# A change to a kernel

A Trainium2 kernel in Tile. Each change is traced through the code before it is run; then its result is given, and at the end why.

## The inputs

From the reference program:

~~~python
kernel_name = 'mk_seq_postln_d4_jaxref_r8_78e143'
~~~

The reference program's inputs, by name, type and shape:

~~~text
L0_attn_x: float32 [1, 1024, 256]
L0_attn_Wq: float32 [256, 2048]
L0_attn_Wk: float32 [256, 512]
L0_attn_Wv: float32 [256, 512]
L0_attn_Wo: float32 [2048, 256]
L0_attn_lam: float32 [16]
L0_ffn_Wr: float32 [256, 8]
L0_ffn_Wg: float32 [8, 256, 256]
L0_ffn_Wu: float32 [8, 256, 256]
L0_ffn_Wd: float32 [8, 256, 256]
L1_attn_Wq: float32 [256, 2048]
L1_attn_bq: float32 [2048]
L1_attn_Wk: float32 [256, 2048]
L1_attn_bk: float32 [2048]
L1_attn_Wv: float32 [256, 2048]
L1_attn_bv: float32 [2048]
L1_attn_Wo: float32 [2048, 256]
L1_attn_bo: float32 [256]
L1_ffn_w_gate_up: float32 [2048, 256]
L1_ffn_w_proj: float32 [256, 1024]
L2_attn_W_qkv: float32 [768, 256]
L2_attn_W_proj: float32 [256, 256]
L2_ffn_gate_W_packed: int32 [2048, 128]
L2_ffn_gate_scales: float32 [2048, 8]
L2_ffn_up_W_packed: int32 [2048, 128]
L2_ffn_up_scales: float32 [2048, 8]
L2_ffn_down_W_packed: int32 [256, 1024]
L2_ffn_down_scales: float32 [256, 64]
L3_attn_Wq: float32 [2048, 256]
L3_attn_Wk: float32 [512, 256]
L3_attn_Wv: float32 [512, 256]
L3_attn_Wo: float32 [256, 2048]
L3_attn_q_scale: float32 [128]
L3_attn_k_scale: float32 [128]
L3_ffn_router_w: float32 [64, 256]
L3_ffn_gate_up_proj: float32 [64, 128, 256]
L3_ffn_down_proj: float32 [64, 256, 64]
L3_ffn_shared_gate_w: float32 [64, 256]
L3_ffn_shared_up_w: float32 [64, 256]
L3_ffn_shared_down_w: float32 [256, 64]
L3_ffn_shared_expert_gate_w: float32 [1, 256]
~~~

## The kernel

This version passes the check below. Parts that the changes do not touch are left out, as marked.

~~~python
import math
from contextlib import ExitStack, contextmanager
import ml_dtypes
import numpy as np
import concourse.bass as bass
import concourse.tile as tile
from concourse import mybir
# ... lines 8 to 13 stand in the diff
AF = mybir.ActivationFunctionType
ALU = mybir.AluOpType
AX = mybir.AxisListType
P = 128
T = 1024
NT = T // P
D = 256
NC = D // P
HALF = 512
PAD = 64
NEG = -1e30
LN_EPS = 1e-5
class Kit:
    def __init__(self, ctx, tc):
        self.tc, self.nc = tc, tc.nc
        self.count = 0
        sizes = {
            "const": 1, "state": 1, "w": 10, "st": 16,
        }
# ... lines 33 to 48 stand in the diff
            for n, b in sizes.items():
                self.pools[n] = ctx.enter_context(
                    self.tc.tile_pool(name=f"{n}_{self.count}", bufs=b, reuse_waits="tile")
                )
            for n, b in (("wide", wide), ("bank", 8 - 2 * wide)):
                self.pools[n] = ctx.enter_context(
                    self.tc.tile_pool(
                        name=f"{n}_{self.count}", bufs=b, space=bass.MemoryType.PSUM,
                        reuse_waits="tile",
                    )
                )
            yield
    def tile(self, pool, shape, dtype=F32, tag=None, bufs=None):
        self.count += 1
        tag = tag or pool
        return self.pools[pool].tile(
            list(shape), dtype, tag=tag, name=f"{tag}_{self.count}", bufs=bufs
        )
    def wide(self):
        return self.tile("wide", [P, 2 * HALF])
    def bank(self):
        return self.tile("bank", [P, HALF])
# ... lines 71 to 76 stand in the diff
        def const(tag, shape, dtype=F32):
            return self.tile("const", shape, dtype, tag)
        self.ident = const("ident", [P, P])
        make_identity(nc, self.ident)
        self.causal = const("causal", [P, P])
        make_causal_mask(nc, self.causal, mask_val=NEG)
        self.ones = const("ones", [P, 1])
        nc.gpsimd.memset(self.ones, 1.0)
# ... lines 85 to 88 left out
        iota = const("iota_i", [P, 8], I32)
# ... lines 90 to 97 left out
        self.xT = self.tile("state", [P, NC, PAD + T], tag="xT")
        nc.gpsimd.memset(self.xT[:, :, :PAD], 0.0)
# ... lines 100 to 102 left out
    def xcols(self, c, lo, n):
        return self.xT[:, c, PAD + lo : PAD + lo + n]
    def project(self, out, weight, lo, n):
        for c in range(NC):
            self.nc.tensor.matmul(
                out, lhsT=weight(c), rhs=self.xcols(c, lo, n), start=c == 0, stop=c == NC - 1
            )
    def project_rows(self, out, weight, lo, n=P):
        for c in range(NC):
# ... lines 112 to 118 stand in the diff
                for i in range(2):
                    at = (c * 2 + i) * P
                    cols = slice(c, D, 2) if split else slice(c * P, (c + 1) * P)
# ... lines 122 to 131 stand in the diff
            tiles = range(4 * half, 4 * half + 4)
            stats = self.tile("st", [P, 4, 2])
            for t in tiles:
                six = self.tile("st", [P, 6])
                nc.vector.bn_stats(six, self.x[:, t, :])
                nc.vector.bn_aggr(stats[:, t % 4, :], six)
            rstd = self.rsqrt(stats[:, :, 1], 4, LN_EPS)
            for t in tiles:
                nc.vector.tensor_scalar(
                    self.x[:, t, :], self.x[:, t, :], stats[:, t % 4, 0:1],
                    rstd[:, t % 4 : t % 4 + 1], ALU.subtract, ALU.mult,
                )
    def rsqrt(self, v, n, eps, scale=1.0, tag=None):
        r = self.tile("st", [P, n], tag=tag, bufs=tag and 4)
# ... lines 146 to 148 left out
    def add_rows(self, t, y):
        self.nc.vector.tensor_tensor(self.x[:, t, :], y, self.x[:, t, :], ALU.add)
    def exp_scores(self, scores, n, scale=None):
        nc = self.nc
        nc.vector.tensor_tensor(
            scores[:, n - P : n], scores[:, n - P : n], self.causal, ALU.add
        )
        st = self.tile("st", [P, 3])
        top, total, low = (st[:, i : i + 1] for i in range(3))
        nc.vector.tensor_reduce(top, scores[:, :n], axis=AX.X, op=ALU.max, negate=True)
        if scale is not None:
            nc.vector.tensor_tensor(low, top, scale, ALU.mult)
            top = low
        probs = self.tile("p4", [P, 2 * HALF])
        nc.scalar.activation(
            probs[:, :n], scores[:, :n], AF.Exp, bias=top,
            scale=1.0 if scale is None else scale, accum_out=total,
        )
        return probs, total
    def norm_probs(self, probs, n, total):
        self.nc.vector.reciprocal(total, total)
        self.nc.gpsimd.tensor_scalar(probs[:, :n], probs[:, :n], total, 1.0, ALU.mult, ALU.mult)
    def transpose_probs(self, probs, blocks, pts, slot):
        for lo in range(0, blocks, 4):
            n = min(4, blocks - lo)
            ps = self.bank()
            for i in range(n):
                self.nc.tensor.transpose(
                    ps[:, i * P : (i + 1) * P],
                    probs[:, (lo + i) * P : (lo + i + 1) * P], self.ident,
                )
            self.nc.scalar.copy(
                pts[lo // 4][:, :n, slot * P : (slot + 1) * P],
                ps[:, : n * P].rearrange("p (b q) -> p b q", b=n),
            )
    def scores(self, query, key, n):
        s = self.wide()
        for lo in range(0, n, HALF):
            m = min(HALF, n - lo)
            self.nc.tensor.matmul(
                s[:, lo : lo + m], lhsT=query, rhs=key(lo, m), start=True, stop=True
            )
        return s
    def ffn(self, chunks, count, hidden, beside=iter(())):
        nc = self.nc
        acc = [self.wide() for _ in range(NC)]
        for i, (size, gate, up, down, more) in enumerate(chunks):
            for half in range(2):
                g, u = self.bank()[:size], self.bank()[:size]
                self.project(g, gate, half * HALF, HALF)
                self.project(u, up, half * HALF, HALF)
                h = hidden(g, u, half, more)
                next(beside, None)
                for m in range(NC):
                    nc.tensor.matmul(
                        acc[m][:, half * HALF : (half + 1) * HALF],
                        lhsT=down[:, m * P : (m + 1) * P], rhs=h,
                        start=i == 0, stop=i == count - 1,
                    )
        return acc
    def add_ffn(self, acc, scale=None):
        nc = self.nc
        yT = []
        for m in range(NC):
            y = self.tile("p4", [P, T])
            for half in range(2):
                cols = slice(half * HALF, (half + 1) * HALF)
                (nc.scalar.copy if half else nc.vector.tensor_copy)(y[:, cols], acc[m][:, cols])
            yT.append(y)
        for t in range(NT):
            ps = self.bank()[:, :D]
            for m in range(NC):
                nc.tensor.transpose(
                    ps[:, m * P : (m + 1) * P], yT[m][:, t * P : (t + 1) * P], self.ident
                )
            if scale is None:
                self.add_rows(t, ps)
            else:
                nc.vector.scalar_tensor_tensor(
                    self.x[:, t, :], ps, scale[:, t : t + 1], self.x[:, t, :],
                    ALU.mult, ALU.add,
                )
    def transpose_comb(self, parts, n):
        combT = self.tile("w", [3 * n, T], BF16)
        for half in range(2):
# ... lines 234 to 249 left out
    def selector(self, n):
        t = self.tile("st", [3 * n, n], BF16, tag=f"select{n}", bufs=1)
        for i in range(3):
            cols = self.ident[: 3 * n, i * n : (i + 1) * n]
# ... lines 254 to 258 left out
class Pipe:
    def __init__(self, k):
        self.k, self.first, self.second, self.rest, self.queued = k, None, None, [], []
# ... lines 262 to 265 left out
    def advance(self, new=None):
# ... lines 267 to 272 left out
        if self.second:
            probs, n, _, pts_, slot_ = self.second
            k.transpose_probs(probs, n // P, pts_, slot_)
        self.second = self.first
        self.first = None
# ... lines 278 to 289 left out
def window_masks(k):
# ... lines 291 to 293 left out
    for h in range(2):
        rows = slice(h * 64, h * 64 + 64)
        nc.gpsimd.memset(mask, 0.0)
        for first in range(2):
# ... lines 298 to 309 left out
    for h in (0, 64):
        rows = slice(h, h + 64)
# ... lines 312 to 315 left out
def attn0(k, a):
# ... lines 317 to 325 left out
    def load(g):
        cols = slice(g * 512, (g + 1) * 512)
# ... lines 328 to 348 left out
    def rotated(weight, half, first, second, scale):
        parts = []
# ... lines 351 to 368 left out
    def operands(g, half):
# ... lines 370 to 373 left out
        cols = slice(PAD + half * HALF, PAD + (half + 1) * HALF)
# ... lines 375 to 387 left out
        ps = k.bank()
# ... lines 389 to 399 left out
    with k.in_order():
        for _ in operands(*runs[0]):
# ... lines 402 to 404 left out
        for i in range(len(units) + 3):
# ... lines 406 to 412 left out
            if i < len(units):
                g, t = units[i]
                if t % 4 == 0:
                    for _ in ahead:
                        pass
                    at = i // 4 + 1
# ... lines 419 to 434 left out
def attn0_probs(k, t, g, queries, keys, lam):
    nc = k.nc
    sc = k.wide()
    for r in range(2):
        rows = slice(r * 64, r * 64 + 64)
# ... lines 440 to 446 left out
    for f in range(2):
        for b in range(2):
            for r in range(2):
                rows = slice(r * 64, r * 64 + 64)
# ... lines 451 to 457 left out
    top, total = st[:, 0, :], st[:, 1, :]
# ... lines 459 to 462 left out
    for r in range(2):
        for f in range(2):
            for b in range(2):
                at = r * 4 + f * 2 + b
                nc.scalar.activation(
                    e[:, r, f, b, :], sc[:, r, f, b, :], AF.Exp, bias=top[:, at : at + 1],
                    accum_out=total[:, at : at + 1],
                )
    yield
    by = total.rearrange("p (r f b) -> p r f b", r=2, f=2)
# ... lines 473 to 475 left out
    nc.vector.tensor_tensor(
        factor, factor, lam[:, g, :].unsqueeze(2).to_broadcast([P, 2, 2]), ALU.mult
    )
    diff = k.tile("diff", [P, 2, 2, P])
    for r in range(2):
        for b in range(2):
            nc.vector.scalar_tensor_tensor(
                diff[:, r, b, :], e[:, r, 1, b, :], factor[:, r, b : b + 1], e[:, r, 0, b, :],
                ALU.mult, ALU.add,
# ... lines 485 to 488 left out
    yield
    nc.vector.scalar_tensor_tensor(norm, by[:, :, 0, :], 1e-6, sums, ALU.mult, ALU.add)
# ... lines 491 to 493 left out
    nc.gpsimd.tensor_tensor(four, four, norm.unsqueeze(2).to_broadcast([P, 4, P]), ALU.mult)
    yield four
def attn0_values(k, t, g, four, values, wo):
    nc = k.nc
    ps = k.bank()
# ... lines 499 to 501 left out
    nc.scalar.copy(pt.rearrange("p r b n -> p (r b n)"), ps)
    yield
    out = k.bank()
# ... lines 505 to 511 left out
    nc.scalar.copy(
        oT.rearrange("p h b n -> p b h n"), out.rearrange("p (b h n) -> p b h n", b=2, n=64)
    )
    yield
    y = k.bank()[:, :D]
    for i in range(4):
        nc.tensor.matmul(
            y, lhsT=oT[:, i % 2 * 2 + i // 2].rearrange("p b n -> p (b n)"), rhs=wo[:, i, :],
            start=i == 0, stop=i == 3,
        )
    k.add_rows(t, y)
def project_heads(k, b, oT, wo):
    y = k.bank()[:, :D]
    for h in range(4):
        k.nc.tensor.matmul(
# ... lines 527 to 534 stand in the diff
        k.project_rows(ps[:, t, :], lambda c: wr[:, c, :], t * P)
    logits, top, comb, other = (
        t.rearrange("p (t e) -> p t e", t=NT)
        for t in (k.tile("st", [P, NT * 8], tag="route", bufs=6) for _ in range(4))
    )
    nc.vector.tensor_copy(logits, ps)
    which = k.tile("st", [P, NT * 8], U32, tag="route", bufs=6)
    which = which.rearrange("p (t e) -> p t e", t=NT)
# ... lines 543 to 545 left out
    st = k.tile("st", [P, 4, NT], tag="route", bufs=6)
    p1, p2, i1, i2 = (st[:, i, :] for i in range(4))
    nc.vector.tensor_tensor(p2, top[:, :, 1], top[:, :, 0], ALU.subtract)
    nc.scalar.activation(p2, p2, AF.Exp)
    nc.vector.tensor_scalar(p1, p2, 1.0, None, ALU.add)
# ... lines 551 to 554 left out
    shape = [P, NT, 8]
    for out, index, prob in ((comb, i1, p1), (other, i2, p2)):
        nc.vector.tensor_tensor(
            out, k.iota8.unsqueeze(1).to_broadcast(shape),
            index.unsqueeze(2).to_broadcast(shape), ALU.is_equal,
        )
        nc.vector.tensor_tensor(out, out, prob.unsqueeze(2).to_broadcast(shape), ALU.mult)
    nc.vector.tensor_tensor(comb, comb, other, ALU.add)
    parts = k.tile("t2", [P, NT, 3, 8])
    k.split3([parts[:, :, i, :] for i in range(3)], comb, [P, NT, 8])
    combT = k.transpose_comb(parts, 8)
    select = k.selector(8)
    def chunks():
        wd = None
        for e in range(8):
            gu = k.tile("w", [P, 2, NC, 256])
            for i, n in enumerate(("L0_ffn_Wg", "L0_ffn_Wu")):
                nc.sync.dma_start(out=gu[:, i], in_=a[n][e].rearrange("(c p) f -> p c f", p=P))
            if e % 2 == 0:
                rows = a["L0_ffn_Wd"][e : e + 2]
                wd = k.weights([P, 4, D], rows.rearrange("e (i p) h -> p (e i) h", p=P))
            for i in range(2):
                cols = slice(i * P, (i + 1) * P)
                yield (
                    P, lambda c, w=gu, s=cols: w[:, 0, c, s], lambda c, w=gu, s=cols: w[:, 1, c, s],
                    wd[:, (e % 2) * 2 + i, :], e,
                )
    def hidden(g, u, half, e):
        by = spread(k, select[:, e : e + 1].to_broadcast([24, P]), combT, half)
        s, h = k.tile("t2", [P, HALF]), k.tile("t2", [P, HALF])
        nc.scalar.activation(s, g, AF.Silu)
# ... lines 586 to 592 stand in the diff
        by, lhsT=select, rhs=combT[:, half * HALF : (half + 1) * HALF], start=True, stop=True
    )
    return by
def attn1(k, a):
    nc = k.nc
    scale = 1.0 / math.sqrt(128)
    bq, bk = (k.tile("const", [P, 16], tag=n) for n in ("bq", "bk"))
    nc.sync.dma_start(out=bq, in_=a["L1_attn_bq"])
    nc.sync.dma_start(out=bk, in_=a["L1_attn_bk"])
    wq, ws, queries, keys, values = [], {}, {}, {}, {}
    def load(g):
        cols = slice(g * 512, (g + 1) * 512)
        wk, wv = (
            k.weights([P, NC, 512], a[n][:, cols].rearrange("(c p) f -> p c f", p=P))
            for n in ("L1_attn_Wk", "L1_attn_Wv")
        )
        wo = k.weights([P, 4, D], a["L1_attn_Wo"][cols, :].rearrange("(h p) m -> p h m", p=P))
        bv = k.tile("bv", [P, 512])
        nc.sync.dma_start(out=bv, in_=a["L1_attn_bv"][cols].unsqueeze(0).to_broadcast([P, 512]))
        ws[g] = wk, wv, wo, bv
    for i in range(4):
        wq.append(
            k.weights(
                [P, NC, 512],
# ... lines 617 to 620 left out
    bo = k.tile("bv", [P, D], tag="bo", bufs=1)
    nc.sync.dma_start(out=bo, in_=a["L1_attn_bo"].unsqueeze(0).to_broadcast([P, D]))
    def make_queries(g, j):
        if j == 0:
            queries[g] = k.tile("q", [P, 4, T])
        ps = k.bank()[:, :256]
        k.project(ps, lambda c: wq[j // 4][:, c, (j % 4) * P : (j % 4 + 1) * P], g * 256, 256)
        nc.vector.tensor_scalar(
            queries[g].rearrange("p h (t j) -> p h t j", j=16)[:, :, :, j],
            ps.rearrange("p (h t) -> p h t", h=4), bq[:, j : j + 1], scale, ALU.add, ALU.mult,
        )
    def make_keys(g, h, half):
        if half == 0:
            keys[g, h] = k.tile("k", [P, T])
        ps, at = k.bank(), 4 * g + h
        k.project(ps, lambda c: ws[g][0][:, c, h * P : (h + 1) * P], half * HALF, HALF)
        nc.scalar.activation(
            keys[g, h][:, half * HALF : (half + 1) * HALF], ps, AF.Identity,
            bias=bk[:, at : at + 1],
        )
    def make_values(g, t):
        vt = values[g, t] = k.tile("v", [P, 512])
        ps = k.bank()
        k.project_rows(ps, lambda c: ws[g][1][:, c, :], t * P)
        nc.vector.tensor_tensor(vt, ps, ws[g][3], ALU.add)
# ... lines 646 to 659 left out
        while piece not in done:
# ... lines 661 to 663 left out
    def add_up(g, half):
        for s in range(4):
# ... lines 666 to 674 left out
            if s % 2:
                yield
    def attend(g, h, half, pts):
        out = k.bank()
        for b in range(4 * half + 4):
            lo = max(0, b - 4 * half) * P
            nc.tensor.matmul(
                out[:, lo:], lhsT=values[g, b][:, h * P : (h + 1) * P],
                rhs=pts[b // 4][:, b % 4, lo:], start=b == 0, stop=b == 4 * half + 3,
            )
            if b % 2:
                yield
        oT = outs[g, h, half] = k.tile("ot", [P, HALF])
        nc.vector.tensor_copy(oT, out)
        if h == 3:
            yield from add_up(g, half)
    with k.in_order():
        pipe = Pipe(k)
        for g, h, half, s in units:
            if (h, half, s) == (0, 0, 1) and g < 3:
                load(g + 1)
            if s == 0:
                ensure(make_queries, g, 15)
                ensure(make_keys, g, h, half)
                pts = [k.tile("pt", [P, 4, HALF]) for _ in range(half + 1)]
            blocks = 4 * half + s + 1
            pipe.unit(
                queries[g][:, h, (blocks - 1) * P : blocks * P],
                lambda lo, n: keys[g, h][:, lo : lo + n], blocks, pts, s,
            )
            for _ in range(2):
# ... lines 706 to 708 left out
                if pieces[0][0] is make_values and pieces[0][2] >= 4 and g:
# ... lines 710 to 718 left out
def ternary(k, source, shape, out):
    nc = k.nc
    raw = k.tile("prep", shape, tag="raw", bufs=2)
    nc.sync.dma_start(out=raw, in_=source)
    raw = raw if len(shape) == 2 else raw.rearrange("p a b -> p (a b)")
    size, sign, mean, over = (
        k.tile("prep", [P, HALF], BF16, tag=n, bufs=2) for n in ("size", "sign", "mean", "over")
    )
    nc.scalar.activation(size, raw, AF.Abs)
    nc.scalar.activation(sign, raw, AF.Sign)
    ps = k.bank()
    nc.tensor.matmul(ps, lhsT=k.blocks, rhs=size, start=True, stop=True)
    least = float(ml_dtypes.bfloat16(1e-8))
    nc.vector.tensor_scalar(mean, ps, 1.0 / 64, least, ALU.mult, ALU.max)
    yield
    nc.vector.scalar_tensor_tensor(over, mean, 257.0 / 512, size, ALU.mult, ALU.is_lt)
# ... lines 735 to 787 stand in the diff
            ps[:, t : t + 1], lhsT=squares[:, t * P : (t + 1) * P], rhs=k.ones,
            start=True, stop=True,
        )
    norm = k.rsqrt(ps, NT, float(np.finfo(np.float32).eps), 1.0 / 1024)
    k.add_ffn(acc, norm)
def attn2(k, a):
    nc = k.nc
    wq, wk = (
        k.weights([P, NC, 512], a[n].rearrange("(c p) f -> p c f", p=P))
        for n in ("L2_attn_Wq", "L2_attn_Wk")
    )
    wv = k.weights([P, NC, D], a["L2_attn_Wv"].rearrange("(c p) f -> p c f", p=P))
    wo = k.weights([P, 4, D], a["L2_attn_W_proj"].rearrange("(h p) m -> p h m", p=P))
    mark = k.tile("const", [P, 1], tag="mark")
    nc.vector.tensor_reduce(mark, k.ident[:, 16::32], axis=AX.X, op=ALU.add)
    pick = k.tile("const", [P, P], tag="pick")
    nc.gpsimd.tensor_copy(
        pick.rearrange("p (j i) -> p j i", i=32),
        k.ident[:, 16::32].unsqueeze(2).to_broadcast([P, 4, 32]),
# ... lines 807 to 811 left out
    def operands(ch):
        cols = slice(ch * P, (ch + 1) * P)
        queries[ch], keys[ch] = k.tile("q", [P, T]), k.tile("k", [P, T])
        for half in range(2):
            for w, t in ((wq, queries[ch]), (wk, keys[ch])):
                ps = k.bank()
                k.project(ps, lambda c: w[:, c, cols], half * HALF, HALF)
                to = t[:, half * HALF : (half + 1) * HALF]
                if w is wq:
                    nc.scalar.activation(to, ps, AF.Copy, scale=1.0 / 16)
                else:
                    nc.scalar.activation(to, ps, AF.Identity, bias=mark)
                yield
    def make_values():
        for t in range(NT):
# ... lines 827 to 829 left out
            ps = k.bank()[:, :D]
            k.project_rows(ps, lambda c: wv[:, c, :], t * P)
            nc.vector.tensor_copy(vt[:, :, :16], ps.rearrange("p (h d) -> p h d", d=16))
            values.append(vt.rearrange("p h d -> p (h d)"))
            yield
    def rows(j):
        return slice(32 * j, 32 * j + 32)
    def maxima(ch, half, top):
        for s in range(4):
            b = 4 * half + s
            to = [top[:, s, pair * 64 + 16 : pair * 64 + 64 : 32] for pair in range(2)]
            st = k.tile("st", [P, 2, 2, 2]) if half else None
            for i, lo in enumerate((0, HALF)[: half + 1]):
                n = min(HALF, (b + 1) * P - lo)
                for pair in (1, 0):
                    part = st[:, pair, i, :] if half else to[pair]
                    sc = k.wide().rearrange("p (j n) -> p j n", j=2)
# ... lines 847 to 865 left out
        ps = k.bank()
        for s in range(4):
            nc.tensor.transpose(ps[:, s * P : (s + 1) * P], top[:, s, :], k.ident)
        cols = queries[ch][:, half * HALF : (half + 1) * HALF]
        nc.vector.tensor_tensor(cols, cols, ps, ALU.add)
        found.append((ch, half))
    def attend(ch, half, out):
        def apply(b, pt):
            lo = max(0, b - 4 * half) * P
            for j in range(4):
                at = (4 * ch + j) * 32
# ... lines 877 to 880 left out
        before = None
        for b in range(4 * half + 4):
            diag = b - 4 * half
            lo = max(0, diag) * P
            pt = k.tile("pt", [P, 4, HALF])
            for pair in range(2):
# ... lines 887 to 896 left out
                if diag >= 0:
                    part = two[:, :, lo : lo + P]
# ... lines 899 to 908 left out
    def finish(ch, half, out, outs):
# ... lines 910 to 917 left out
        for _ in range(4):
# ... lines 919 to 925 left out
        for _ in range(4):
            yield
        ps = k.bank()
        nc.tensor.matmul(ps, lhsT=pick, rhs=sums, start=True, stop=True)
        nc.vector.tensor_tensor(sums, sums, ps, ALU.mult)
        outs.append(sums)
        yield
        if ch < 3:
            return
        for s in range(4):
            y = k.bank()[:, :D]
# ... lines 937 to 942 left out
            yield
    def in_turn(*steps):
        for s in steps:
            yield from s
    with k.in_order():
# ... lines 948 to 950 left out
        for _ in operands(0):
            pass
        beside = in_turn(operands(1), make_values(), operands(2), operands(3))
        ahead = in_turn(*(maxima(*u, tops[i % 2]) for i, u in enumerate(units)))
        for _ in range(8):
            next(ahead)
            next(beside, None)
            next(beside, None)
        ending = iter(())
        for ch, half in units:
            while (ch, half) not in found:
                next(ahead, None)
            while len(values) < 4 * half + 4:
                next(beside)
            out = k.bank()
            for step, _ in enumerate(attend(ch, half, out)):
                if ch == 3 or half or keys[ch + 1] and step >= 2:
                    next(ahead, None)
                next(beside, None)
                next(ending, None)
            for _ in ending:
                pass
            ending = finish(ch, half, out, outs[half])
            next(ending)
        for _ in ending:
            pass
def dequantize(k, packed, scales, out):
    nc = k.nc
    for i in range(2):
        c, s = (k.tile("prep", [P, HALF], I32, tag=n, bufs=1) for n in ("c", "s"))
        v = k.tile("prep", [P, HALF], tag="v", bufs=2)
        for t, bits in ((c, 7), (s, 8)):
            if i:
                nc.vector.tensor_scalar(
                    t, packed, 4, bits, ALU.logical_shift_right, ALU.bitwise_and
                )
            else:
                nc.vector.tensor_scalar(t, packed, bits, None, ALU.bitwise_and)
        nc.vector.tensor_scalar(v, c, 2.0, -8.0, ALU.mult, ALU.add)
        nc.vector.scalar_tensor_tensor(v, c, 2.0, v, ALU.subtract, ALU.max)
        nc.vector.scalar_tensor_tensor(v, c, 0.5, v, ALU.mult, ALU.max)
# ... lines 992 to 1040 stand in the diff
                    units = slice(n * 256 + i, (n + 1) * 256, 2)
                    yield (
                        P, lambda c, w=gate, s=units: w[:, c, s],
                        lambda c, w=up, s=units: w[:, c, s], down[:, i, n, :], None,
                    )
    def hidden(g, u, half, more):
        t, h = (k.tile("t2", [P, HALF]) for _ in range(2))
        nc.scalar.activation(t, g, AF.Square)
        nc.vector.tensor_scalar(t, t, 0.044715, 1.0, ALU.mult, ALU.add)
        nc.vector.tensor_tensor(t, g, t, ALU.mult)
        nc.scalar.activation(t, t, AF.Tanh, scale=0.7978845608028654)
# ... lines 1052 to 1058 stand in the diff
    nc.sync.dma_start(out=qs, in_=a["L3_attn_q_scale"])
    nc.sync.dma_start(out=ks, in_=a["L3_attn_k_scale"])
    wk, wv = (
        k.weights([P, NC, 512], a[n].rearrange("(c p) f -> p c f", p=P))
        for n in ("L3_attn_Wk", "L3_attn_Wv")
    )
    ws = {}
    def load(g):
        cols = slice(g * 512, (g + 1) * 512)
        wq = k.weights(
            [P, NC, 512], a["L3_attn_Wq"][:, cols].rearrange("(c p) f -> p c f", p=P)
        )
        ws[g] = wq, k.weights(
            [P, 4, D], a["L3_attn_Wo"][cols, :].rearrange("(h p) m -> p h m", p=P)
# ... lines 1073 to 1076 left out
    raw, total, keys, values, queries, factors = {}, {}, {}, {}, {}, {}
    def make_rows(t):
        half = t // 4
        if t % 4 == 0:
            raw[half], total[half] = k.tile("raw", [P, 4, 512]), k.tile("st", [P, 16])
        ps = k.bank()
        k.project_rows(ps, lambda c: wk[:, c, :], t * P)
        rows = raw[half][:, t % 4, :]
        nc.vector.tensor_copy(rows, ps)
        waste = k.tile("t2", [P, P], tag="waste", bufs=2)
        for h in range(4):
            nc.scalar.activation(
                waste, rows[:, h * P : (h + 1) * P], AF.Square,
                accum_out=total[half][:, t % 4 * 4 + h : t % 4 * 4 + h + 1],
            )
    def norm_rows(half):
        norm = k.rsqrt(total[half], 16, 1e-6, 1.0 / 128)
        heads = raw[half].rearrange("p t (h d) -> p (t h) d", h=4)
        nc.gpsimd.tensor_tensor(
            heads, heads, norm.unsqueeze(2).to_broadcast([P, 16, P]), ALU.mult
        )
    def make_keys(half, h):
        if half == 0:
            keys[h] = k.tile("k", [P, T])
        ps = k.bank()
# ... lines 1102 to 1108 left out
    def make_values(t):
        vt = values[t] = k.tile("v", [P, 512])
        ps = k.bank()
        k.project_rows(ps, lambda c: wv[:, c, :], t * P)
        nc.vector.tensor_copy(vt, ps)
    squares = {}
    def make_queries(g, half, h):
        qt = queries[g, half, h] = k.tile("q", [P, HALF])
        ps = k.bank()
        k.project(ps, lambda c: ws[g][0][:, c, h * P : (h + 1) * P], half * HALF, HALF)
        nc.vector.tensor_scalar(qt, ps, qs, None, ALU.mult)
        squares[h] = k.tile("t2", [P, HALF])
        nc.scalar.activation(squares[h], ps, AF.Square)
    def make_factors(g, half):
        ps = k.bank()
# ... lines 1124 to 1127 left out
        sums = k.tile("t2", [P, HALF], tag="sums", bufs=1)
        nc.scalar.copy(sums, ps)
        ps = k.bank()
# ... lines 1131 to 1147 left out
        for half in range(2):
# ... lines 1149 to 1155 left out
        while piece not in done:
# ... lines 1157 to 1194 left out
def ffn3(k, a):
# ... lines 1196 to 1199 left out
    logits, gate = k.bank().rearrange("p (t e) -> p t e", t=NT), k.bank()[:, :NT]
# ... lines 1201 to 1205 left out
    low, total, inv = (st[:, i, :] for i in range(3))
    probs, rest = (k.tile("t2", [P, NT, 64]) for _ in range(2))
    comb = k.tile("p4", [P, NT, 2, 33])
    shape = [P, NT, 64]
    nc.vector.tensor_reduce(low, logits, axis=AX.X, op=ALU.max, negate=True)
    nc.vector.tensor_tensor(probs, logits, low.unsqueeze(2).to_broadcast(shape), ALU.add)
    nc.scalar.activation(probs, probs, AF.Exp)
    nc.vector.tensor_reduce(total, probs, axis=AX.X, op=ALU.add)
    nc.vector.reciprocal(inv, total)
    nc.vector.tensor_tensor(probs, probs, inv.unsqueeze(2).to_broadcast(shape), ALU.mult)
    for t in range(NT):
        top = k.tile("st", [P, 8])
        nc.vector.max(top, probs[:, t, :])
        nc.vector.match_replace(rest[:, t, :], top, probs[:, t, :], 0.0)
    nc.vector.tensor_tensor(probs, probs, rest, ALU.subtract)
    nc.vector.tensor_reduce(total, probs, axis=AX.X, op=ALU.add)
    nc.vector.reciprocal(inv, total)
    nc.vector.tensor_tensor(
        comb[:, :, :, :32], probs.rearrange("p t (g e) -> p t g e", g=2),
        inv.unsqueeze(2).unsqueeze(3).to_broadcast([P, NT, 2, 32]), ALU.mult,
    )
    nc.gpsimd.memset(comb[:, :, 0, 32], 0.0)
    nc.scalar.activation(comb[:, :, 1, 32], gate, AF.Sigmoid)
    combT = []
    for group in range(2):
        parts = k.tile("p4", [P, NT, 3, 33])
        k.split3([parts[:, :, i, :] for i in range(3)], comb[:, :, group, :], [P, NT, 33])
        combT.append(k.transpose_comb(parts, 33))
    select = k.selector(33)
    def chunks():
        gu = wd = None
        for p in range(32):
            if p % 2 == 0:
                gu = k.weights(
                    [P, NC, 512],
                    a["L3_ffn_gate_up"][:, p * 256 : (p + 2) * 256].rearrange(
                        "(c p) f -> p c f", p=P
                    ),
                )
            if p % 4 == 0:
                wd = k.weights([P, 4, D], a["L3_ffn_down"][:, p * D : (p + 4) * D])
            at = (p % 2) * 256
            yield (
                P, lambda c, w=gu, s=slice(at, at + P): w[:, c, s],
                lambda c, w=gu, s=slice(at + P, at + 2 * P): w[:, c, s], wd[:, p % 4, :], p,
            )
        gu = k.weights([P, NC, P], a["L3_ffn_shared_gate_up"].rearrange("(c p) f -> p c f", p=P))
        wd = k.weights([64, D], a["L3_ffn_shared_down"])
        yield (64, lambda c: gu[:, c, :64], lambda c: gu[:, c, 64:], wd, 32)
    chosen = [None]
    def hidden(g, u, half, p):
        n = g.shape[0]
        group, at = (1, 32) if n == 64 else (p // 16, p % 16 * 2)
        if half == 0:
            chosen[0] = k.tile("t2", [99, n], BF16, tag="t1", bufs=4)
            nc.gpsimd.tensor_copy(
                chosen[0].rearrange("r (e u) -> r e u", u=64),
                select[:, at : at + n // 64].unsqueeze(2).to_broadcast([99, n // 64, 64]),
            )
        by = spread(k, chosen[0], combT[group], half)
        s, h = (k.tile("t2", [P, HALF])[:n] for _ in range(2))
        nc.scalar.activation(s, g, AF.Silu)
        nc.vector.tensor_tensor(h, s, u, ALU.mult)
        nc.vector.tensor_tensor(h, by, h, ALU.mult)
        return h
    k.add_ffn(k.ffn(chunks(), 33, hidden))
STAGES = (attn0, ffn0, attn1, ffn1, attn2, ffn2, attn3, ffn3)
SCOPES = {
# ... lines 1274 to 1288 stand in the diff
    k = Kit(ctx, tc)
# ... lines 1290 to 1307 stand in the diff
        np.float32
    )
    angle = inv[:, None] * np.arange(T, dtype=np.float32)[None, :]
    cos, sin = np.cos(angle).astype(np.float32), np.sin(angle).astype(np.float32)
    return np.concatenate([cos, cos]), np.concatenate([sin, sin])
def laid_out(inputs):
    a = {n: np.asarray(v) for n, v in inputs.items()}
    a["L0_attn_x"] = a["L0_attn_x"].reshape(T, D)
# ... lines 1316 to 1320 left out
    for n in ("bq", "bk"):
        a[f"L1_attn_{n}"] = a[f"L1_attn_{n}"].reshape(16, P).T
    for n in ("w_gate_up", "w_proj"):
        a[f"L1_ffn_{n}"] = a[f"L1_ffn_{n}"].T
    qkv = a.pop("L2_attn_W_qkv")
    for i, n in enumerate(("Wq", "Wk", "Wv")):
        a[f"L2_attn_{n}"] = qkv[i * D : (i + 1) * D].T
# ... lines 1328 to 1332 left out
    padded[:, :16] = a["L2_attn_W_proj"].T.reshape(16, 16, D)
    a["L2_attn_W_proj"] = padded.reshape(512, D)
    for n in ("gate", "up", "down"):
        for w in ("W_packed", "scales"):
            a[f"L2_ffn_{n}_{w}"] = a[f"L2_ffn_{n}_{w}"].T
    for n in ("Wq", "Wk", "Wv", "Wo"):
        a[f"L3_attn_{n}"] = a[f"L3_attn_{n}"].T
    for n in ("q_scale", "k_scale"):
        a[f"L3_attn_{n}"] = a[f"L3_attn_{n}"].reshape(P, 1)
    a["L3_ffn_router_w"] = a["L3_ffn_router_w"].T
    a["L3_ffn_shared_expert_gate_w"] = a["L3_ffn_shared_expert_gate_w"].reshape(NC, P).T
    gate_up = a.pop("L3_ffn_gate_up_proj").reshape(32, 2, 2, 64, D)
    a["L3_ffn_gate_up"] = gate_up.transpose(4, 0, 2, 1, 3).reshape(D, 64 * P)
    down = a.pop("L3_ffn_down_proj").reshape(32, 2, D, 64)
    a["L3_ffn_down"] = down.transpose(1, 3, 0, 2).reshape(P, 32 * D)
    a["L3_ffn_shared_gate_up"] = np.concatenate(
        [a.pop("L3_ffn_shared_gate_w"), a.pop("L3_ffn_shared_up_w")]
    ).T
    a["L3_ffn_shared_down"] = a.pop("L3_ffn_shared_down_w").T
    return {n: np.ascontiguousarray(v) for n, v in a.items()}
def kernel(**inputs):
    import concourse.bacc as bacc
    from concourse.bass_utils import run_bass_kernel_spmd
    arrays = {f"in_{n}_dram": v for n, v in laid_out(inputs).items()}
    nc = bacc.Bacc("TRN2", target_bir_lowering=False, num_devices=1)
    a = {
        n[3:-5]: nc.dram_tensor(n, v.shape, mybir.dt.from_np(v.dtype), kind="ExternalInput").ap()
        for n, v in arrays.items()
    }
    out = nc.dram_tensor("out_0_dram", (T, D), F32, kind="ExternalOutput").ap()
# ... lines 1363 to 1365 left out
    return r.results[0]["out_0_dram"].reshape(1, T, D)
~~~

## The check

Each version is built for the chip and then run in the instruction-level simulator with its race detector on. The run must end, and the outputs must be finite and agree with the reference within bounds. A version can fail by a data race, a semaphore race, a deadlock, NaN or inf, wrong values, a read of memory that it has not written, or a refusal by the build. The simulator fills memory that was never written with NaN and refuses most reads of bytes that still belong to an earlier tile. Tile gives a tile its slot at its first write; tiles of one tag take their slots in the order in which the code first writes them, while other ready work may be reordered; a deadlock over slots is found when the kernel is built.

## Change 1, to the kernel above

~~~diff
--- before.py
+++ after.py
@@ -8,6 +8,7 @@
 from concourse._compat import with_exitstack
 from concourse.masks import make_causal_mask, make_identity
 F32 = mybir.dt.float32
+F32R = mybir.dt.float32r
 BF16 = mybir.dt.bfloat16
 I32 = mybir.dt.int32
 U32 = mybir.dt.uint32
@@ -33,16 +34,10 @@
         self.pools = {
             n: ctx.enter_context(tc.tile_pool(name=n, bufs=b)) for n, b in sizes.items()
         }
-        self.dequantized, self.kept = {}, {}
+        self.pools["dram"] = ctx.enter_context(
+            tc.tile_pool(name="dram", bufs=1, space=bass.MemoryType.DRAM)
+        )
         self.constants()
-    def keep(self, name, bufs, until, side):
-        self.kept[until] = ExitStack()
-        self.pools[name] = self.kept[until].enter_context(
-            self.tc.tile_pool(name=name, bufs=bufs, side=side, reuse_waits="tile")
-        )
-    def close(self, stage):
-        if stage in self.kept:
-            self.kept[stage].close()
     @contextmanager
     def scope(self, wide=2, **sizes):
         with ExitStack() as ctx:
@@ -71,6 +66,10 @@
     def weights(self, shape, source):
         t = self.tile("w", shape)
         self.nc.sync.dma_start(out=t, in_=source)
+        return t
+    def reload(self, stored, dtype=F32):
+        t = self.tile("w", [P, 2, HALF], dtype)
+        (self.nc.sync if dtype == stored.dtype else self.nc.gpsimd).dma_start(out=t, in_=stored)
         return t
     def constants(self):
         nc = self.nc
@@ -112,7 +111,7 @@
             self.nc.tensor.matmul(
                 out, lhsT=self.xcols(c, lo, n), rhs=weight(c), start=c == 0, stop=c == NC - 1
             )
-    def transpose_x(self, split=False):
+    def transpose_x(self, split=False, parts=None):
         for t in range(0, NT, 2):
             ps = self.bank()
             for c in range(NC):
@@ -122,10 +121,14 @@
                     self.nc.tensor.transpose(
                         ps[:, at : at + P], self.x[:, t + i, cols], self.ident
                     )
-            self.nc.vector.tensor_copy(
-                self.xT[:, :, PAD + t * P : PAD + (t + 2) * P],
-                ps.rearrange("p (c n) -> p c n", c=NC),
-            )
+            ps = ps.rearrange("p (c n) -> p c n", c=NC)
+            if parts:
+                self.split2(ps, *(part[:, :, t * P : (t + 2) * P] for part in parts))
+            else:
+                self.nc.vector.tensor_copy(self.xT[:, :, PAD + t * P : PAD + (t + 2) * P], ps)
+    def split2(self, x, high, low):
+        self.nc.scalar.copy(high, x)
+        self.nc.vector.tensor_tensor(low, x, high.bitcast(F32), ALU.subtract)
     def layernorm(self):
         nc = self.nc
         for half in range(2):
@@ -527,8 +530,18 @@
             y, lhsT=oT[:, h * P : (h + 1) * P], rhs=wo[:, h, :], start=h == 0, stop=h == 3
         )
     k.add_rows(b, y)
-def ffn0(k, a, beside):
+def ffn0(k, a):
     nc = k.nc
+    def prepare():
+        first, second = ffn1_weights(k, a), ffn2_weights(k, a)
+        for _ in range(24):
+            next(first)
+            next(second)
+            yield
+        for rest in (first, second):
+            for _ in rest:
+                pass
+    beside = prepare()
     wr = k.weights([P, NC, 8], a["L0_ffn_Wr"].rearrange("(c p) e -> p c e", p=P))
     ps = k.bank()[:, : NT * 8].rearrange("p (t e) -> p t e", t=NT)
     for t in range(NT):
@@ -586,7 +599,10 @@
         nc.vector.scalar_tensor_tensor(h, s, 7.0, u, ALU.min, ALU.mult)
         nc.vector.tensor_tensor(h, by, h, ALU.mult)
         return h
-    k.add_ffn(k.ffn(chunks(), 16, hidden, beside))
+    acc = k.ffn(chunks(), 16, hidden, beside)
+    for _ in beside:
+        pass
+    k.add_ffn(acc)
 def spread(k, select, combT, half):
     by = k.bank()[: select.shape[1]]
     k.nc.tensor.matmul(
@@ -735,53 +751,65 @@
     nc.vector.tensor_tensor(mean, mean, size, ALU.subtract)
     nc.vector.tensor_tensor(size, size, mean, ALU.add)
     nc.vector.tensor_tensor(over, over, sign, ALU.mult)
-    nc.vector.tensor_tensor(out, size, over, ALU.mult)
+    nc.vector.tensor_tensor(size, size, over, ALU.mult)
+    nc.sync.dma_start(out=out, in_=size)
     yield
 def ffn1_weights(k, a):
     k.ternary = []
     for j in range(2):
-        for i in (0, 2):
-            cols = slice((i + j) * 512, (i + j + 1) * 512)
-            for c in range(NC):
-                k.ternary.append(k.tile("codes", [P, HALF], BF16))
-                rows = a["L1_ffn_w_gate_up"][c * P : (c + 1) * P, cols]
-                yield from ternary(k, rows, [P, 512], k.ternary[-1])
-        for i in range(0, 4, 2):
-            k.ternary.append(k.tile("codes", [P, HALF], BF16))
-            rows = a["L1_ffn_w_proj"][(4 * j + i) * P : (4 * j + i + 2) * P, :]
-            yield from ternary(
-                k, rows.rearrange("(n p) h -> p n h", p=P), [P, 2, D], k.ternary[-1]
-            )
-def ffn1(k, a, beside):
+        for n in ("gate", "up", "down"):
+            k.ternary.append(k.tile("dram", [P, 2, HALF], BF16, tag=f"ternary_{n}{j}"))
+            for i in range(2):
+                out = k.ternary[-1][:, i, :]
+                if n == "down":
+                    at = (4 * j + 2 * i) * P
+                    rows = a["L1_ffn_w_proj"][at : at + 2 * P, :]
+                    rows = rows.rearrange("(n p) h -> p n h", p=P)
+                    yield from ternary(k, rows, [P, 2, D], out)
+                else:
+                    at = (j + (2 if n == "up" else 0)) * 512
+                    rows = a["L1_ffn_w_gate_up"][i * P : (i + 1) * P, at : at + 512]
+                    yield from ternary(k, rows, [P, 512], out)
+def ffn1(k, a):
     nc = k.nc
+    tiles = [k.reload(t, F32R) for t in k.ternary]
+    xs = [k.tile("parts", [P, NC, T], F32R) for _ in range(2)]
+    k.transpose_x(parts=xs)
     squares = k.tile("p4", [P, T])
-    def chunks():
-        for j in range(2):
-            tiles = [k.tile("w", [P, 2, 512]) for _ in range(3)]
-            for i in range(6):
-                to, of = tiles[i // 2][:, i % 2, :], k.ternary[6 * j + i]
-                (nc.gpsimd if i % 2 else nc.vector).tensor_copy(to, of)
-            gate, up, down = tiles
-            down = down.rearrange("p a (b h) -> p (a b) h", b=2)
-            for i in range(4):
-                cols = slice(i * P, (i + 1) * P)
-                yield (
-                    P, lambda c, w=gate, s=cols: w[:, c, s], lambda c, w=up, s=cols: w[:, c, s],
-                    down[:, i, :], 4 * j + i,
-                )
-    def hidden(g, u, half, i):
-        s, h = (k.tile("t2", [P, HALF]) for _ in range(2))
-        nc.scalar.activation(s, g, AF.Silu)
-        nc.vector.tensor_tensor(h, s, u, ALU.mult)
-        cols = squares[:, half * HALF : (half + 1) * HALF]
-        if i == 0:
-            nc.gpsimd.tensor_tensor(cols, h, h, ALU.mult)
-        else:
-            sq = k.tile("t2", [P, HALF])
-            nc.gpsimd.tensor_tensor(sq, h, h, ALU.mult)
-            nc.gpsimd.tensor_tensor(cols, cols, sq, ALU.add)
-        return h
-    acc = k.ffn(chunks(), 8, hidden, beside)
+    acc = [k.wide() for _ in range(NC)]
+    def project(out, weight, lo):
+        for c in range(NC):
+            for i, part in enumerate(xs):
+                nc.tensor.matmul(
+                    out, lhsT=weight[:, c, :], rhs=part[:, c, lo : lo + HALF],
+                    start=c == i == 0, stop=c == i == 1,
+                )
+    for i in range(8):
+        gate, up, down = tiles[i // 4 * 3 : i // 4 * 3 + 3]
+        cols = slice(i % 4 * P, (i % 4 + 1) * P)
+        down = down.rearrange("p a (b h) -> p (a b) h", b=2)[:, i % 4, :]
+        for half in range(2):
+            g, u = k.bank(), k.bank()
+            project(g, gate[:, :, cols], half * HALF)
+            project(u, up[:, :, cols], half * HALF)
+            s, h, square = (k.tile("t2", [P, HALF]) for _ in range(3))
+            nc.scalar.activation(s, g, AF.Silu)
+            nc.vector.tensor_tensor(h, s, u, ALU.mult)
+            parts = [k.tile("t2", [P, HALF], F32R) for _ in range(2)]
+            k.split2(h, *parts)
+            total = squares[:, half * HALF : (half + 1) * HALF]
+            if i == 0:
+                nc.gpsimd.tensor_tensor(total, h, h, ALU.mult)
+            else:
+                nc.scalar.activation(square, h, AF.Square)
+                nc.gpsimd.tensor_tensor(total, total, square, ALU.add)
+            for m in range(NC):
+                for n, part in enumerate(parts):
+                    nc.tensor.matmul(
+                        acc[m][:, half * HALF : (half + 1) * HALF],
+                        lhsT=down[:, m * P : (m + 1) * P], rhs=part,
+                        start=i == n == 0, stop=i == 7 and n == 1,
+                    )
     ps = k.bank()[:, :NT]
     for t in range(NT):
         nc.tensor.matmul(
@@ -992,49 +1020,44 @@
         nc.vector.scalar_tensor_tensor(v, s, 4.0, v, ALU.subtract, ALU.mult)
         if i == 0:
             nc.gpsimd.tensor_scalar(scales, scales, -0.25, None, ALU.mult)
-        nc.gpsimd.tensor_tensor(out[i], v, scales, ALU.mult)
+        nc.gpsimd.tensor_tensor(out[:, i, :], v, scales, ALU.mult)
         yield
-def ffn2_weights(k, a, j, pool):
+def ffn2_weights(k, a):
     nc = k.nc
-    cols = slice(j * 512, (j + 1) * 512)
-    tiles = []
-    k.dequantized[j] = tiles
-    for n in ("gate", "up", "down"):
-        packed = k.tile("prep", [P, HALF], I32, tag="packed", bufs=2)
-        scales = k.tile("prep", [P, HALF], tag="scales", bufs=2)
-        if n != "down":
-            nc.sync.dma_start(out=packed, in_=a[f"L2_ffn_{n}_W_packed"][:, cols])
-            nc.sync.dma_start(
-                out=scales,
-                in_=a[f"L2_ffn_{n}_scales"][:, cols].unsqueeze(1).to_broadcast([8, 16, 512]),
-            )
-        else:
-            nc.sync.dma_start(
-                out=packed.rearrange("p (n h) -> p n h", n=2),
-                in_=a["L2_ffn_down_W_packed"][2 * j * P : (2 * j + 2) * P, :].rearrange(
-                    "(n p) h -> p n h", p=P
-                ),
-            )
-            for i in range(2):
-                rows = a["L2_ffn_down_scales"][(2 * j + i) * 8 : (2 * j + i + 1) * 8, :]
+    k.dequantized = []
+    for j in range(4):
+        cols = slice(j * 512, (j + 1) * 512)
+        for n in ("gate", "up", "down"):
+            packed = k.tile("prep", [P, HALF], I32, tag="packed", bufs=2)
+            scales = k.tile("prep", [P, HALF], tag="scales", bufs=2)
+            if n != "down":
+                nc.sync.dma_start(out=packed, in_=a[f"L2_ffn_{n}_W_packed"][:, cols])
                 nc.sync.dma_start(
-                    out=scales[:, i * D : (i + 1) * D],
-                    in_=rows.unsqueeze(1).to_broadcast([8, 16, D]),
-                )
-        w = k.tile(pool, [P, 2, 512])
-        tiles.append(w)
-        yield from dequantize(k, packed, scales, [w[:, 0, :], w[:, 1, :]])
+                    out=scales,
+                    in_=a[f"L2_ffn_{n}_scales"][:, cols].unsqueeze(1).to_broadcast([8, 16, 512]),
+                )
+            else:
+                nc.sync.dma_start(
+                    out=packed.rearrange("p (n h) -> p n h", n=2),
+                    in_=a["L2_ffn_down_W_packed"][2 * j * P : (2 * j + 2) * P, :].rearrange(
+                        "(n p) h -> p n h", p=P
+                    ),
+                )
+                for i in range(2):
+                    rows = a["L2_ffn_down_scales"][(2 * j + i) * 8 : (2 * j + i + 1) * 8, :]
+                    nc.sync.dma_start(
+                        out=scales[:, i * D : (i + 1) * D],
+                        in_=rows.unsqueeze(1).to_broadcast([8, 16, D]),
+                    )
+            out = k.tile("prep", [P, 2, HALF], tag="decoded", bufs=2)
+            k.dequantized.append(k.tile("dram", [P, 2, HALF], tag=f"decoded_{n}{j}"))
+            yield from dequantize(k, packed, scales, out)
+            nc.sync.dma_start(out=k.dequantized[-1], in_=out)
 def ffn2(k, a):
     nc = k.nc
-    def beside():
-        for j in range(1, 4):
-            yield from ffn2_weights(k, a, j, "w")
-    beside = beside()
     def chunks():
         for j in range(4):
-            while j not in k.dequantized or len(k.dequantized[j]) < 3:
-                next(beside)
-            gate, up, down = k.dequantized[j]
+            gate, up, down = (k.reload(t) for t in k.dequantized[3 * j : 3 * j + 3])
             down = down.rearrange("p i (n h) -> p i n h", n=2)
             for n in range(2):
                 for i in range(2):
@@ -1052,7 +1075,7 @@
         nc.vector.scalar_tensor_tensor(h, t, 1.0, g, ALU.add, ALU.mult)
         nc.vector.scalar_tensor_tensor(h, h, 0.5, u, ALU.mult, ALU.mult)
         return h
-    k.add_ffn(k.ffn(chunks(), 16, hidden, beside))
+    k.add_ffn(k.ffn(chunks(), 16, hidden))
 def attn3(k, a):
     nc = k.nc
     qs, ks = (k.tile("const", [P, 1], tag=n) for n in ("qs", "ks"))
@@ -1274,15 +1297,11 @@
     attn0: dict(wide=2, mask=1, rope=1, k=4, v=16, q=4, t=4, e=3, diff=4, pt=3, ot=3),
     ffn0: dict(p4=3, t2=8, prep=1),
     attn1: dict(q=2, k=5, v=12, pt=3, p4=3, ot=8, bv=1),
-    ffn1: dict(p4=4, t2=8, prep=1),
+    ffn1: dict(p4=4, t2=15, parts=2),
     attn2: dict(wide=3, q=4, k=4, v=8, pt=4, ot=6, tops=2),
-    ffn2: dict(p4=3, t2=8, prep=1),
+    ffn2: dict(p4=3, t2=8),
     attn3: dict(q=12, k=4, v=8, pt=4, p4=3, ot=3, t2=4, raw=2),
     ffn3: dict(p4=4, t2=8),
-}
-BESIDE = {
-    ffn0: (("codes", 12, ffn1, "right"), ffn1_weights),
-    ffn1: (("early", 3, ffn2, "left"), lambda k, a: ffn2_weights(k, a, 0, "early")),
 }
 @with_exitstack
 def four_layers(ctx: ExitStack, tc: tile.TileContext, a, out):
@@ -1290,18 +1309,11 @@
     nc = tc.nc
     nc.sync.dma_start(out=k.x, in_=a["L0_attn_x"].rearrange("(t p) d -> p t d", p=P))
     for stage in STAGES:
-        more = None
-        if stage in BESIDE:
-            kept, prepare = BESIDE[stage]
-            k.keep(*kept)
-            more = prepare(k, a)
         with k.scope(**SCOPES[stage]):
-            k.transpose_x(split=stage is ffn2)
-            stage(k, a, *([more] if more else []))
-            for _ in more or ():
-                pass
+            if stage is not ffn1:
+                k.transpose_x(split=stage is ffn2)
+            stage(k, a)
             k.layernorm()
-        k.close(stage)
     nc.sync.dma_start(out=out.rearrange("(t p) d -> p t d", p=P), in_=k.x)
 def rope_tables():
     inv = (1.0 / 10000.0 ** (np.arange(0, 128, 2, dtype=np.float32) / np.float32(128))).astype(
~~~

### Trace

1. Hunks in order.
- A name `F32R`.
- Kit loses `keep`, `close`, `kept` and `dequantized`, and gains a DRAM pool, bufs=1.
- `reload` fills tag w with [P,2,HALF], on sync, or on gpsimd when dtypes differ.
- `transpose_x(parts=)` and `split2`.
- `ffn0` builds its own `prepare` generator over both weight generators and drains it before `add_ffn`.
- `ternary` multiplies into `size`, then a DMA to DRAM. `ffn1_weights` stores six BF16 DRAM tiles.
- `ffn1` is rewritten with F32R operands: tags w, parts, t2, p4, its own PSUM loop.
- `dequantize` writes `out[:, i, :]`; `ffn2_weights` stores twelve F32 DRAM tiles; `ffn2` reloads them.
- SCOPES: ffn1 t2=15, parts=2, no prep; ffn2 no prep. `BESIDE` is gone and the main loop is simpler.

2. Do the bare `next(first)` and `next(second)` calls run out early? Inside a generator a StopIteration would become an error. `ternary` yields after `mean` and at its end, two per piece; pieces are 2 j x 3 names x 2 i = 12, so 24. `dequantize` yields once per i, two per call; calls are 4 x 3 = 12, so 24. `range(24)` matches both exactly. At the 24th call `second` is suspended inside its last `dequantize`, before the last `nc.sync.dma_start(out=k.dequantized[-1], in_=out)`. The `for rest in (first, second)` loop resumes it and issues that store.

3. Is `prepare` driven to its end? `ffn` calls `next(beside, None)` 16 x 2 = 32 times. The 25th performs the drain, later ones return None, and `for _ in beside` then finds nothing. All eighteen DRAM tiles are written in ffn0, ahead of ffn1 and ffn2 in program order.

4. Leftover names: `k.keep`, `k.close`, `k.kept` are only used in deleted lines. `k.ternary` and `k.dequantized` are set at the first `next` of each generator, before any reader. Every stage is called as `stage(k, a)`, and the new signatures of ffn0 and ffn1 agree.

5. Prep slots in ffn0. First trip: raw, size, sign, mean, over at 2 slots each; packed, scales, v, decoded at 2; c and s at 1. `decoded` of call n is stored at the resume that begins call n+1, and call n+2 is the first to need that slot. The store depends only on the two gpsimd multiplies, so no wait circles back. Call 12 behaves the same. `size` is held until its store to DRAM ends, which waits on nothing later. Bytes: raw 4 KiB, four BF16 tags 8, packed 4, scales 4, c and s 4, v 4, decoded 8, total 36 KiB. With w 40, t2 about 16, p4 12, x and xT about 17, the sum is near 121 KiB plus small tiles, far below about 208.

6. PSUM in ffn0: wide=2 gives four banks and `bank` has 4. Per half the first writes are g, u, `by` in `spread`, then, in every other one of the first 24 halves, `ternary`'s ps. That ps is freed by the `mean` instruction, and g and u by the hidden arithmetic, none of which needs a later bank. The drain before `add_ffn` uses no new bank after the 24 rounds.

7. Layout of the ternary tiles. The list is gate0, up0, down0, gate1, up1, down1. In ffn1 `tiles[i // 4 * 3 : i // 4 * 3 + 3]` gives 0:3 for i=0..3 and 3:6 for i=4..7. gate[:, c, cols] holds rows c*P and columns j*512 + (i%4)*P, as stored by `at = (j + ...) * 512`. down: slot a holds rows (4j+2a)*P on, viewed as p (n h); `"p a (b h) -> p (a b) h"` at i%4 yields row block 4j+i%4. For i=5 that is j=1, block 5, matching the hidden unit block. `size * over` in place is elementwise at the same addresses, and the product is the same as the earlier one into BF16.

8. `reload` in ffn1: dtype F32R against BF16 sends it to gpsimd. The Trainium skill's DMA page ties casts to the GpSimd queue and says that a float32r destination always casts, so the engine choice is the legal one. Ternary values are exact in any such rounding. Six w slots of ten stay live, each 2 x 512 x 4 = 4 KiB; earlier holders of those slots belong to attn1 and finish without needing ffn1. Order between DRAM store and reload: both name the same pool tile, whose accesses Tile tracks, so the reload waits on both half stores.

9. `split2` in `transpose_x`: ps [P,2,256] is read by ScalarE into `high` (F32R), then VectorE reads ps and `high.bitcast(F32)` into `low`. One PSUM input and one SBUF input, which the PSUM page permits. VectorE waits for `high`, so the two engines do not read the bank together. For t=0,2,4,6 the columns 0:256 up to 768:1024 cover all T. No PAD shift is used, and the reader takes `lo : lo + HALF` without PAD. Is xT stale anywhere? ffn1 no longer reads it, and attn2 rewrites it in its own `transpose_x`.

10. Precision: high plus low carries the residual of the rounding, both times exact ternary weights, accumulated in fp32. The squares come from full-precision h. No loss beyond a small residue is seen.

11. Accumulation flags. `start=c == i == 0` is true only at (0,0), `stop=c == i == 1` only at (1,1), the first and last of four matmuls. The inner i is local to `project`. For acc, `start=i == n == 0` is true once per (m, half) and `stop` at i=7, n=1. Each half of a wide tile is one 2 KiB bank, so open groups share no zero region. In `project` and in the matmuls into acc both operands are F32R.

12. t2 slots in ffn1: s, h, two parts, and square from i=1: five per half, 15 slots being three halves. First writes go s, h, part0, part1, square in the code's order. At i=0 `square` is never written and so takes no slot; nothing reads it. Half 3's s waits on half 0's s, read by VectorE only. The slot of a part is freed by its down matmuls, which precede later matmuls. No cycle appears. p4=4 holds squares and two yT tiles. `total` is first written whole at i=0 for each half before the add at i=1.

13. ffn2: `k.dequantized[3 * j : 3 * j + 3]` holds gate, up, down of j; F32 equals F32, so sync loads. Three w slots per j, ten available; j=3 needs slots freed by j=0. The down view is unchanged.

14. Remaining doubt lies in the builder: `bitcast` on a whole tile in `k.split2(h, *parts)`, `.dtype` on a DRAM tile, and an unwritten `square`. The printed lines show none of these refused.

15. Weighing: no fault was traced. The riskiest new access is the reload of the ternary DRAM tiles as F32R; `(self.nc.sync if dtype == stored.dtype else self.nc.gpsimd)` puts the cast on the legal queue, and the drain ahead of `k.add_ffn(acc)` in ffn0 writes every tile first. The forecast is a pass, with a build refusal over F32R handling as the main alternative.

Verdict before the run: it passes the check (chance of passing: 82 in 100).

### Result

The version passed the check. It also gave the right result on a Trainium2 chip.

## Why change 1 passed

A near version was refused by the build:

~~~text
ValueError: only gpsimd can initiate dmas that cast (dtypes that differ, or float32r to float32r), but attempted to cast in_=AP(tensor=Tile(name='whole_524_2611', shape=VecI64([128, 512]), dtype=dt.float32r, base_partition=0, manual_sbuf_range=None, manual_base_name=None, donated_from=None), offset=0, ap=[[512, 128], [1, 512]], const_val=None, runtime_checks=(), dep_tracking_offset=None) to out=AP(tensor=Tile(name='ternary_gate0_505_2563', shape=VecI64([128, 2, 512]), dtype=dt.float32r, base_partition=0, manual_sbuf_range=None, manual_base_name=None, donated_from=None), offset=0, ap=[[1024, 128], [1, 512]], const_val=None, runtime_checks=(), dep_tracking_offset=None)
[cut]
~~~

From that version to this one:

~~~diff
--- before.py
+++ after.py
@@ -68,7 +68,7 @@
         self.nc.sync.dma_start(out=t, in_=source)
         return t
-    def reload(self, stored):
-        t = self.tile("w", [P, 2, HALF], stored.dtype)
-        self.nc.sync.dma_start(out=t, in_=stored)
+    def reload(self, stored, dtype=F32):
+        t = self.tile("w", [P, 2, HALF], dtype)
+        (self.nc.sync if dtype == stored.dtype else self.nc.gpsimd).dma_start(out=t, in_=stored)
         return t
     def constants(self):
@@ -752,7 +752,6 @@
     nc.vector.tensor_tensor(size, size, mean, ALU.add)
     nc.vector.tensor_tensor(over, over, sign, ALU.mult)
-    whole = k.tile("prep", [P, HALF], F32R, tag="whole", bufs=2)
-    nc.vector.tensor_tensor(whole, size, over, ALU.mult)
-    nc.sync.dma_start(out=out, in_=whole)
+    nc.vector.tensor_tensor(size, size, over, ALU.mult)
+    nc.sync.dma_start(out=out, in_=size)
     yield
 def ffn1_weights(k, a):
@@ -760,5 +759,5 @@
     for j in range(2):
         for n in ("gate", "up", "down"):
-            k.ternary.append(k.tile("dram", [P, 2, HALF], F32R, tag=f"ternary_{n}{j}"))
+            k.ternary.append(k.tile("dram", [P, 2, HALF], BF16, tag=f"ternary_{n}{j}"))
             for i in range(2):
                 out = k.ternary[-1][:, i, :]
@@ -774,5 +773,5 @@
 def ffn1(k, a):
     nc = k.nc
-    tiles = [k.reload(t) for t in k.ternary]
+    tiles = [k.reload(t, F32R) for t in k.ternary]
     xs = [k.tile("parts", [P, NC, T], F32R) for _ in range(2)]
     k.transpose_x(parts=xs)
~~~

The change could most easily have broken at its DMAs that touch float32r. The deciding rule is in the message, "only gpsimd can initiate dmas that cast (dtypes that differ, or float32r to float32r)"; the Trainium skill's DMA page agrees, giving casts to GpSimd only and saying that a float32r destination always casts.

The near version multiplied into `whole`, a float32r tile, and sent it with `nc.sync.dma_start(out=out, in_=whole)` to a float32r DRAM tile. Equal dtypes did not help, and the build refused that store at `ternary_gate0`. Its `reload` also sent float32r to float32r on sync, which the same rule would refuse; not run, since the build stopped first.

The passing version keeps the store free of float32r. `size` is BF16, the DRAM tile is BF16, and `nc.sync.dma_start(out=out, in_=size)` casts nothing. The cast occurs once, on reload: `k.reload(t, F32R)` finds F32R unequal to the stored BF16, so `(self.nc.sync if dtype == stored.dtype else self.nc.gpsimd)` picks gpsimd. The F32 reloads in ffn2 match their stored dtype and stay on sync, legally. The `next(beside, None)` calls in `ffn` run `prepare` to its end during ffn0, so every store is issued before ffn1 reads; `for _ in beside` then finds nothing left.

The trace in hindsight. The forecast was right. Step 8 decided it: the cast reload goes to gpsimd. The store, where the near version was refused, was left unchecked for its queue, though steps 1 and 7 set down its BF16 dtype.

Step 12 is false: "Half 3's s waits on half 0's s". `square` is unwritten at i=0, as that step itself says, so halves 0 and 1 take four slots each, half 2 takes five, 13 in all. Half 3's s and h take the 14th and 15th; its first part is the one that waits on half 0's s. No cycle follows.

Step 15 is loose where it says that the drain "writes every tile first": the 24 rounds issue every store but the last of `second`, and the 25th `next(beside, None)` issues that one, as steps 2 and 3 say.

The pass settles step 14's doubts over `bitcast`, `.dtype` on a DRAM tile and the unwritten `square`. Step 5's sum includes x, whose declaration is left out.

To carry over. When a change sends float32r tiles through DRAM, check the queue of each store and reload separately: equal float32r dtypes on both sides still count as a cast, which only gpsimd may issue.
